# Product quarters spread over more PSUM banks, with re-paced gathers and earlier turns, in a DLRM tower kernel

A Trainium2 kernel in raw Bass, reviewed for correctness before it was run.

## The reference

~~~python
import numpy as np
import jax
import jax.numpy as jnp
def _softmax(x, axis=-1):
    return jax.nn.softmax(x, axis=axis)
def _gelu(x):
    return jax.nn.gelu(x, approximate=True)
def _silu(x):
    return jax.nn.silu(x)
def _sigmoid(x):
    return jax.nn.sigmoid(x)
def _layernorm(x, axis=-1, eps=1e-05):
    m = jnp.mean(x, axis=axis, keepdims=True)
    v = jnp.var(x, axis=axis, keepdims=True)
    return (x - m) / jnp.sqrt(v + eps)
def _scatter_add(tgt, idx, src, axis=0):
    return tgt.at[idx].add(src)
def _segment_sum(src, seg, n):
    return jax.ops.segment_sum(src, seg, n)
kernel_name = 'mk_dlrm_tower_d1_rec_r8_ae8f63'
def setup_inputs(seed: int=0):
    np.random.seed(seed)
    _w = jnp.asarray
    def _rec_inputs():
        import jax
        import jax.numpy as jnp
        _tk = jax.random.key(seed)
        dense_ctx = jax.random.normal(jax.random.fold_in(_tk, 190), (512, 16), jnp.float32)
        ids = jnp.stack([jax.random.randint(jax.random.fold_in(_tk, 200 + f), (512,), 0, v, jnp.int32) for f, v in enumerate([1000, 125000, 12500, 1000, 12500, 1250, 1000, 12500, 1250, 1000, 1250, 1250, 12500, 12500, 1000, 12500, 1250, 1000, 1250, 12500, 1000, 1000, 12500, 1000, 1000, 1000, 1000])], axis=1)
        tbl_0 = 0.05 * jax.random.normal(jax.random.fold_in(_tk, 500 + 0), (1000, 128), jnp.float32)
        tbl_1 = 0.05 * jax.random.normal(jax.random.fold_in(_tk, 500 + 1), (125000, 128), jnp.float32)
        tbl_2 = 0.05 * jax.random.normal(jax.random.fold_in(_tk, 500 + 2), (12500, 128), jnp.float32)
        tbl_3 = 0.05 * jax.random.normal(jax.random.fold_in(_tk, 500 + 3), (1000, 128), jnp.float32)
        tbl_4 = 0.05 * jax.random.normal(jax.random.fold_in(_tk, 500 + 4), (12500, 128), jnp.float32)
        tbl_5 = 0.05 * jax.random.normal(jax.random.fold_in(_tk, 500 + 5), (1250, 128), jnp.float32)
        tbl_6 = 0.05 * jax.random.normal(jax.random.fold_in(_tk, 500 + 6), (1000, 128), jnp.float32)
        tbl_7 = 0.05 * jax.random.normal(jax.random.fold_in(_tk, 500 + 7), (12500, 128), jnp.float32)
        tbl_8 = 0.05 * jax.random.normal(jax.random.fold_in(_tk, 500 + 8), (1250, 128), jnp.float32)
        tbl_9 = 0.05 * jax.random.normal(jax.random.fold_in(_tk, 500 + 9), (1000, 128), jnp.float32)
        tbl_10 = 0.05 * jax.random.normal(jax.random.fold_in(_tk, 500 + 10), (1250, 128), jnp.float32)
        tbl_11 = 0.05 * jax.random.normal(jax.random.fold_in(_tk, 500 + 11), (1250, 128), jnp.float32)
        tbl_12 = 0.05 * jax.random.normal(jax.random.fold_in(_tk, 500 + 12), (12500, 128), jnp.float32)
        tbl_13 = 0.05 * jax.random.normal(jax.random.fold_in(_tk, 500 + 13), (12500, 128), jnp.float32)
        tbl_14 = 0.05 * jax.random.normal(jax.random.fold_in(_tk, 500 + 14), (1000, 128), jnp.float32)
        tbl_15 = 0.05 * jax.random.normal(jax.random.fold_in(_tk, 500 + 15), (12500, 128), jnp.float32)
        tbl_16 = 0.05 * jax.random.normal(jax.random.fold_in(_tk, 500 + 16), (1250, 128), jnp.float32)
        tbl_17 = 0.05 * jax.random.normal(jax.random.fold_in(_tk, 500 + 17), (1000, 128), jnp.float32)
        tbl_18 = 0.05 * jax.random.normal(jax.random.fold_in(_tk, 500 + 18), (1250, 128), jnp.float32)
        tbl_19 = 0.05 * jax.random.normal(jax.random.fold_in(_tk, 500 + 19), (12500, 128), jnp.float32)
        tbl_20 = 0.05 * jax.random.normal(jax.random.fold_in(_tk, 500 + 20), (1000, 128), jnp.float32)
        tbl_21 = 0.05 * jax.random.normal(jax.random.fold_in(_tk, 500 + 21), (1000, 128), jnp.float32)
        tbl_22 = 0.05 * jax.random.normal(jax.random.fold_in(_tk, 500 + 22), (12500, 128), jnp.float32)
        tbl_23 = 0.05 * jax.random.normal(jax.random.fold_in(_tk, 500 + 23), (1000, 128), jnp.float32)
        tbl_24 = 0.05 * jax.random.normal(jax.random.fold_in(_tk, 500 + 24), (1000, 128), jnp.float32)
        tbl_25 = 0.05 * jax.random.normal(jax.random.fold_in(_tk, 500 + 25), (1000, 128), jnp.float32)
        tbl_26 = 0.05 * jax.random.normal(jax.random.fold_in(_tk, 500 + 26), (1000, 128), jnp.float32)
        _rk = jax.random.fold_in(_tk, 7)
        W_top1 = 0.0521996 * jax.random.normal(jax.random.fold_in(_tk, 801), (367, 512), jnp.float32)
        W_top2 = 0.0441942 * jax.random.normal(jax.random.fold_in(_tk, 802), (512, 256), jnp.float32)
        W_top3 = 0.0625 * jax.random.normal(jax.random.fold_in(_tk, 803), (256, 1), jnp.float32)
        b_top1 = jnp.zeros((512,), jnp.float32)
        b_top2 = jnp.zeros((256,), jnp.float32)
        return (dense_ctx, ids, tbl_0, tbl_1, tbl_2, tbl_3, tbl_4, tbl_5, tbl_6, tbl_7, tbl_8, tbl_9, tbl_10, tbl_11, tbl_12, tbl_13, tbl_14, tbl_15, tbl_16, tbl_17, tbl_18, tbl_19, tbl_20, tbl_21, tbl_22, tbl_23, tbl_24, tbl_25, tbl_26, W_top1, b_top1, W_top2, b_top2, W_top3)
    dense_ctx, ids, tbl_0, tbl_1, tbl_2, tbl_3, tbl_4, tbl_5, tbl_6, tbl_7, tbl_8, tbl_9, tbl_10, tbl_11, tbl_12, tbl_13, tbl_14, tbl_15, tbl_16, tbl_17, tbl_18, tbl_19, tbl_20, tbl_21, tbl_22, tbl_23, tbl_24, tbl_25, tbl_26, W_top1, b_top1, W_top2, b_top2, W_top3 = _rec_inputs()
    def _L0_rec_setup():
        import jax, jax.numpy as jnp
        import numpy as np
        B, F, D = (2048, 27, 128)
        _TRIL_I, _TRIL_J = np.tril_indices(F, k=-1)
        key = jax.random.key(seed)
        features = jax.random.normal(key, (B, F, D), dtype=jnp.float32)
        return {'features': features}
    _L0_rec_all = _L0_rec_setup()
    _L0_rec_in = {k: v for k, v in _L0_rec_all.items() if k in ()}
    del _L0_rec_all
    return {'dense_ctx': dense_ctx, 'ids': ids, 'tbl_0': tbl_0, 'tbl_1': tbl_1, 'tbl_2': tbl_2, 'tbl_3': tbl_3, 'tbl_4': tbl_4, 'tbl_5': tbl_5, 'tbl_6': tbl_6, 'tbl_7': tbl_7, 'tbl_8': tbl_8, 'tbl_9': tbl_9, 'tbl_10': tbl_10, 'tbl_11': tbl_11, 'tbl_12': tbl_12, 'tbl_13': tbl_13, 'tbl_14': tbl_14, 'tbl_15': tbl_15, 'tbl_16': tbl_16, 'tbl_17': tbl_17, 'tbl_18': tbl_18, 'tbl_19': tbl_19, 'tbl_20': tbl_20, 'tbl_21': tbl_21, 'tbl_22': tbl_22, 'tbl_23': tbl_23, 'tbl_24': tbl_24, 'tbl_25': tbl_25, 'tbl_26': tbl_26, 'W_top1': W_top1, 'b_top1': b_top1, 'W_top2': W_top2, 'b_top2': b_top2, 'W_top3': W_top3}
def reference(dense_ctx, ids, tbl_0, tbl_1, tbl_2, tbl_3, tbl_4, tbl_5, tbl_6, tbl_7, tbl_8, tbl_9, tbl_10, tbl_11, tbl_12, tbl_13, tbl_14, tbl_15, tbl_16, tbl_17, tbl_18, tbl_19, tbl_20, tbl_21, tbl_22, tbl_23, tbl_24, tbl_25, tbl_26, W_top1, b_top1, W_top2, b_top2, W_top3):
    import jax
    import jax.numpy as jnp
    def _L0_rec_ref(features):
        import jax, jax.numpy as jnp
        import numpy as np
        B, F, D = (2048, 27, 128)
        _TRIL_I, _TRIL_J = np.tril_indices(F, k=-1)
        xactions = jnp.einsum('bfd,bgd->bfg', features, features)
        activations = xactions[:, _TRIL_I, _TRIL_J]
        return activations
    e = jnp.stack([tbl_0[ids[:, 0]], tbl_1[ids[:, 1]], tbl_2[ids[:, 2]], tbl_3[ids[:, 3]], tbl_4[ids[:, 4]], tbl_5[ids[:, 5]], tbl_6[ids[:, 6]], tbl_7[ids[:, 7]], tbl_8[ids[:, 8]], tbl_9[ids[:, 9]], tbl_10[ids[:, 10]], tbl_11[ids[:, 11]], tbl_12[ids[:, 12]], tbl_13[ids[:, 13]], tbl_14[ids[:, 14]], tbl_15[ids[:, 15]], tbl_16[ids[:, 16]], tbl_17[ids[:, 17]], tbl_18[ids[:, 18]], tbl_19[ids[:, 19]], tbl_20[ids[:, 20]], tbl_21[ids[:, 21]], tbl_22[ids[:, 22]], tbl_23[ids[:, 23]], tbl_24[ids[:, 24]], tbl_25[ids[:, 25]], tbl_26[ids[:, 26]]], axis=1)
    z = _L0_rec_ref(e)
    z = z.reshape(z.shape[0], -1)
    h = jnp.concatenate([z, dense_ctx], axis=1)
    h = jnp.maximum(h @ W_top1 + b_top1, 0.0)
    h = jnp.maximum(h @ W_top2 + b_top2, 0.0)
    y = h @ W_top3
    return y
_drawn_inputs = setup_inputs
def setup_inputs(seed=0):
    import zlib
    import numpy as np
    out = dict(_drawn_inputs(seed))
    spreads = {'b_top1': (0.0, 0.1), 'b_top2': (0.0, 0.1)}
    factors = {}
    for name, (base, spread) in spreads.items():
        noise = np.random.default_rng([zlib.crc32(name.encode()), seed]).standard_normal(out[name].shape)
        drawn = base * np.exp(spread * noise) if base else spread * noise
        out[name] = jnp.asarray(drawn.astype(out[name].dtype))
    for name, factor in factors.items():
        out[name] = (out[name] * factor).astype(out[name].dtype)
    return out
~~~

## The kernel before

This version passed the check below.

~~~python
from contextlib import ExitStack
from itertools import accumulate
import concourse.bass as bass
from concourse import mybir
F32 = mybir.dt.float32
F32R = mybir.dt.float32r
F16 = mybir.dt.float16
I32 = mybir.dt.int32
U32 = mybir.dt.uint32
ALU = mybir.AluOpType
ACT = mybir.ActivationFunctionType
P = 128
DMA = 16
FEATURES = 27
D = 128
LOOKED = [0, 3, 6, 9, 14, 17, 20, 21, 23, 24, 25, 26]
GATHERED = [[1, 2, 4, 5], [7, 8, 10, 11], [12, 13, 15, 16], [18, 19, 22]]
FEATURE_AT = [*LOOKED, *(f for group in GATHERED for f in group)]
N_LOOK = len(LOOKED)
CHUNKS = [8] * N_LOOK
CHUNK_AT = [0, *accumulate(CHUNKS)]
CHUNKS_MOST = max(CHUNKS)
N_GATHER = FEATURES - N_LOOK
GROUPS = len(GATHERED)
TILES = 4
TURNS = TILES * GROUPS
RING = 2
HIGHS = 3
TABLES = 6
ROWS = 3
WARM = 8
COMPARED = [n - 1 for n in CHUNKS]
COMPARED_AT = [0, *accumulate(COMPARED)]
VOCAB_AT = [0] * N_LOOK
ONEHOTS = 10
SLOTS = 32
WEIGHTS = 2 * SLOTS
SIDE = FEATURES
QUARTERS = 4
STEPS = 8
SET = 7
LAID = 5 * SET * SLOTS
SETS = (0, SET, 2 * SET, 3 * SET)
PARTS = [(0, 2), (2, 3), (3, 4)]
WIDEST = 2 * P
CHUNKS_BEFORE = {n: min(CHUNK_AT[N_LOOK], 5 * n // 2 - 20) for n in range(9, 44)}
QUARTERS_BEFORE = {n: min(8, n - 43) for n in range(44, TILES * N_GATHER)}
def pairs_in_order():
    yield [(i, j) for i in range(2 * SET, FEATURES) for j in range(2 * SET)]
    yield [(s + i, s + j) for s in (SET, 3 * SET) for i in range(SET) for j in range(-SET, 0)]
    yield [(s + i, s + j) for s in SETS for i in (4, 5, 6) for j in (0, 1, 2, 3)]
    yield [(s + i, s + j) for s in SETS for i in (2, 3) for j in (0, 1)]
    yield [(s + 6, s + j) for s in SETS for j in (4, 5)]
    yield [(s + 2 * i + 1, s + 2 * i) for s in SETS for i in range(3)]
def turned_by_dve(n):
    return n >= 3 * GROUPS and n % 2 == 0
def turned_before(n, dve):
    return sum(turned_by_dve(x) == dve for x in range(n))
def build(nc, dense_ctx, ids_rows, ids_look, looked, tables, W_top1, b_top1, W_top2, b_top2, W_top3, y):
    batch, n_dense = dense_ctx.shape
    n_in, n_h1 = W_top1.shape
    n_h2 = W_top2.shape[1]
    ends = list(accumulate(len(x) for x in pairs_in_order()))
    starts = [0, *ends[:-1]]
    pairs = ends[-1]
    k1 = [(k, min(P, n_in - k)) for k in range(0, n_in, P)]
    m1, m2 = n_h1 // P, n_h2 // P
    half1 = m1 // 2
    parts = [(a * P, b * P) for a, b in PARTS]
    assert n_in == pairs + n_dense and m2 == 2 and m1 == 4 and batch == TILES * P
    with ExitStack() as ctx:
        def sb(name, shape, dt=F32):
            return ctx.enter_context(nc.sbuf_tensor(name, shape, dt))
        def ps(name, shape):
            return ctx.enter_context(nc.psum_tensor(name, shape, F32))
        def sem(name):
            return ctx.enter_context(nc.semaphore(name))
        ident = sb("ident", [P, P])
        vocab_col = sb("vocab_col", [P, 8], I32)
        vocab = sb("vocab", [P, 8])
        ids_all = sb("ids_all", [P, TILES, FEATURES], I32)
        early = sb("early", [P, TABLES * CHUNKS_MOST * D])
        ids_row = sb("ids_row", [P, ROWS, batch], I32)
        high = sb("high", [P, HIGHS, CHUNKS_MOST, D], F32R)
        low = sb("low", [P, RING, CHUNKS_MOST, D], F32R)
        onehot = sb("onehot", [P, ONEHOTS, batch], F32R)
        distance = sb("distance", [P, batch], F16)
        X = sb("X", [P, 2, N_GATHER, D])
        ET = sb("ET", [P, batch, SLOTS])
        Z = sb("Z", [P, TILES, len(k1) * P])
        ZT = sb("ZT", [P, len(k1), batch])
        h1T = sb("h1T", [P, m1, WIDEST])
        h2T = sb("h2T", [P, m2, WIDEST])
        w1 = sb("w1", [P, len(k1), n_h1])
        w2 = sb("w2", [P, m1, n_h2])
        w3 = sb("w3", [P, m2])
        b1 = sb("b1", [P, m1])
        b2 = sb("b2", [P, m2])
        y_sb = sb("y_sb", [1, batch])
        ps_l = [ps(f"ps_l{i}", [P, 512]) for i in range(2)]
        ps_z = ps("ps_z", [P, 512])
        ps_fill = ps("ps_fill", [P, P])
        ps_x = [ps(f"ps_x{i}", [P, 4, P]) for i in range(2)]
        ps_g = [ps(f"ps_g{i}", [P, 512]) for i in range(2)]
        ps_parts = [ps_l, ps_l, [bank[:, :, :].rearrange("p a b -> p (a b)") for bank in ps_x]]
        tbl = early[:, :].rearrange("v (f x) -> v f x", f=TABLES)
        G = early[:, 0:TILES * SIDE * 32].rearrange("j (t i p) -> j t i p", t=TILES, i=SIDE)
        L = early[:, TILES * SIDE * 32:TILES * SIDE * 32 + RING * LAID].rearrange("p (t x) -> p t x", t=RING)
        ident_zero, ident_ready = sem("ident_zero"), sem("ident_ready")
        numbered, vocab_ready = sem("numbered"), sem("vocab_ready")
        ids_in, row_in = sem("ids_in"), [sem(f"row_in{b}") for b in range(ROWS)]
        high_ready, low_ready = sem("high_ready"), sem("low_ready")
        tbl_in, half_in = [sem(f"tbl_in{f}") for f in range(N_LOOK)], [sem(f"half_in{h}") for h in range(2)]
        onehot_ready, distance_ready, onehot_act = sem("onehot_ready"), sem("distance_ready"), sem("onehot_act")
        chunk_done, et_l = sem("chunk_done"), sem("et_l")
        edge_ready = sem("edge_ready")
        x_in = [[sem(f"x_in{b}{g}") for g in range(GROUPS)] for b in range(2)]
        turned = sem("turned")
        et_x_dve, et_x_act = sem("et_x_dve"), sem("et_x_act")
        dense_in, w1_in, w2_in, small_in = sem("dense_in"), sem("w1_in"), sem("w2_in"), sem("small_in")
        dots, g_dve, g_act = sem("dots"), sem("g_dve"), sem("g_act")
        g_dve_whole, g_act_whole = sem("g_dve_whole"), sem("g_act_whole")
        z_laid, z_dve, z_act = sem("z_laid"), sem("z_dve"), sem("z_act")
        z_turned, zt_kept = sem("z_turned"), sem("zt_kept")
        h1_done, h1_dve, h1_act = sem("h1_done"), sem("h1_dve"), sem("h1_act")
        h2_done, h2_dve, h2_act = sem("h2_done"), sem("h2_dve"), sem("h2_act")
        y_done, y_kept, y_out = sem("y_done"), sem("y_kept"), sem("y_out")
        def half(whole, h):
            n = CHUNKS[0] * D // 2
            return whole[:, h * n:(h + 1) * n]
        def parts_ready(f):
            return f + 2
        block = ctx.enter_context(nc.Block())
        @block.sync
        def _(sp):
            def load_row(f):
                if f >= ROWS:
                    sp.wait_ge(onehot_ready, COMPARED_AT[f - ROWS + 1])
                    sp.wait_ge(onehot_act, f - ROWS + 1)
                sp.dma_start(ids_row[:, f % ROWS, :], ids_look[f, :, :]).then_inc(row_in[f % ROWS], DMA)
            def load_table(f):
                if f >= TABLES:
                    sp.wait_ge(low_ready, parts_ready(f - TABLES))
                sp.dma_start(tbl[:, f % TABLES, 0:CHUNKS[f] * D], looked[f][:, :]).then_inc(tbl_in[f], DMA)
            def load_small():
                with nc.allow_non_contiguous_dma(reason="biases and W_top3, one value per partition"):
                    sp.dma_start(b1[:, :], b_top1.rearrange("(m p) -> p m", p=P)).then_inc(small_in, DMA)
                    sp.dma_start(b2[:, :], b_top2.rearrange("(m p) -> p m", p=P)).then_inc(small_in, DMA)
                    sp.dma_start(w3[:, :], W_top3.rearrange("(m p) o -> p (m o)", p=P)).then_inc(small_in, DMA)
            def load_w1(c):
                k, kn = k1[c]
                sp.dma_start(w1[0:kn, c, :], W_top1[k:k + kn, :]).then_inc(w1_in, DMA)
            def load_w2(h):
                rows = W_top2.rearrange("(c p) n -> p c n", p=P)
                sp.dma_start(w2[:, 2 * h:2 * h + 2, :], rows[:, 2 * h:2 * h + 2, :]).then_inc(w2_in, DMA)
            sp.dma_start(ids_all[:, :, :], ids_rows.rearrange("(t p) f -> p t f", t=TILES)).then_inc(ids_in, DMA)
            for h in range(2):
                sp.dma_start(half(tbl[:, 0, :], h), half(looked[0], h)).then_inc(half_in[h], DMA)
            sp.wait_ge(half_in[0], DMA)
            load_row(1)
            load_table(1)
            load_row(2)
            load_table(2)
            for f in range(3, N_LOOK):
                load_row(f)
                load_table(f)
                if f == 4:
                    load_small()
                if f == 5:
                    sp.dma_start(Z[:, :, pairs:n_in], dense_ctx.rearrange("(t p) c -> p t c", t=TILES)).then_inc(dense_in, DMA)
                if 6 <= f < 6 + len(k1):
                    load_w1(f - 6)
                if 9 <= f < 9 + 2:
                    load_w2(f - 9)
            sp.wait_ge(y_kept, len(PARTS))
            sp.dma_start(y.rearrange("b o -> o b"), y_sb[:, :]).then_inc(y_out, DMA)
            sp.wait_ge(y_out, DMA)
        @block.gpsimd
        def _(pool):
            pool.memset(ident[:, :], 0.0).then_inc(ident_zero, 1)
            pool.iota(vocab_col[:, 0:8], pattern=[[1, 8]], base=0, channel_multiplier=8).then_inc(numbered, 1)
            pool.wait_ge(ident_zero, 1)
            pool.affine_select(out=ident[:, :], in_=ident[:, :], compare_op=ALU.not_equal, fill=1.0,
                               base=0, pattern=[[-1, P]], channel_multiplier=1).then_inc(ident_ready, 1)
            pool.wait_ge(ids_in, DMA)
            for t in range(TILES):
                at = 0
                for g, group in enumerate(GATHERED):
                    if t >= 2:
                        pool.wait_ge(turned, (t - 2) * GROUPS + g + 1)
                    for f in group:
                        n = t * N_GATHER + at
                        if n in CHUNKS_BEFORE:
                            pool.wait_ge(chunk_done, CHUNKS_BEFORE[n])
                        if n in QUARTERS_BEFORE:
                            pool.wait_ge(dots, QUARTERS_BEFORE[n])
                        pool.indirect_dma_start(
                            out=X[:, t % 2, at, :], out_offset=None, in_=tables[f][:, :],
                            in_offset=bass.IndirectOffsetOnAxis(ap=ids_all[:, t, f:f + 1].bitcast(U32), axis=0),
                        ).then_inc(x_in[t % 2][g], DMA)
                        at += 1
        @block.tensor
        def _(pe):
            def look_up(f):
                if f:
                    pe.wait_ge(high_ready, parts_ready(f))
                    pe.wait_ge(low_ready, parts_ready(f))
                if f >= 2:
                    pe.wait_ge(et_l, f - 1)
                for c in range(CHUNKS[f]):
                    at = CHUNK_AT[f] + c
                    if f == 0 and c % (CHUNKS[0] // 2) == 0:
                        pe.wait_ge(high_ready, 2 * c // CHUNKS[0] + 1)
                        pe.wait_ge(low_ready, 2 * c // CHUNKS[0] + 1)
                    if c < COMPARED[f]:
                        pe.wait_ge(onehot_ready, COMPARED_AT[f] + c + 1)
                    else:
                        pe.wait_ge(onehot_act, f + 1)
                    pe.matmul(ps_l[f % 2][:, 0:batch], high[:, f % HIGHS, c, :], onehot[:, at % ONEHOTS, :],
                              start=(c == 0), stop=False)
                    pe.matmul(ps_l[f % 2][:, 0:batch], low[:, f % RING, c, :], onehot[:, at % ONEHOTS, :],
                              start=False, stop=(c == CHUNKS[f] - 1)).then_inc(chunk_done, 1)
            def turn(n):
                t, g = divmod(n, GROUPS)
                size = len(GATHERED[g])
                at = sum(len(x) for x in GATHERED[:g])
                pe.wait_ge(x_in[t % 2][g], (t // 2 + 1) * DMA * size)
                if n >= 2:
                    if turned_by_dve(n - 2):
                        pe.wait_ge(et_x_dve, turned_before(n - 1, True))
                    else:
                        pe.wait_ge(et_x_act, turned_before(n - 1, False))
                for x in range(size):
                    last = pe.transpose(ps_x[n % 2][:, x, :], X[:, t % 2, at + x, :], ident[:, :])
                last.then_inc(turned, 1)
            def products(t, r):
                e = t * QUARTERS + r
                if r == 0:
                    if t == 0:
                        pe.wait_ge(et_l, N_LOOK)
                        pe.wait_ge(edge_ready, 2)
                    if turned_before((t + 1) * GROUPS, True):
                        pe.wait_ge(et_x_dve, turned_before((t + 1) * GROUPS, True))
                    pe.wait_ge(et_x_act, turned_before((t + 1) * GROUPS, False))
                if e >= 2 and e % 2 == 0:
                    pe.wait_ge(g_dve, e)
                if e >= 2 and e % 2 == 1:
                    pe.wait_ge(g_act, e - 1)
                for n in range(STEPS):
                    for h in range(2):
                        first = t * P + 64 * h + 2 * (r * STEPS + n)
                        two = ET[:, first:first + 2, :]
                        last = pe.matmul(ps_g[e % 2][64 * h:64 * h + WEIGHTS, n * 2 * SIDE:(n + 1) * 2 * SIDE],
                                         two.rearrange("d s f -> d (s f)"), two[:, :, 1:SIDE + 1],
                                         start=True, stop=True)
                last.then_inc(dots, 1)
            def fill(n):
                for _ in range(n):
                    pe.matmul(ps_fill[:, :], ident[:, :], ident[:, :], start=True, stop=True)
            def turn_z(t):
                pe.wait_ge(z_dve, 4 * (t + 1))
                pe.wait_ge(z_act, 2 * (t + 1))
                if t == 0:
                    pe.wait_ge(dense_in, DMA)
                else:
                    pe.wait_ge(zt_kept, t)
                for c, (k, kn) in enumerate(k1):
                    last = pe.transpose(ps_z[:, c * P:(c + 1) * P], Z[:, t, k:k + P], ident[:, :])
                last.then_inc(z_turned, 1)
            def first_layer(n):
                start, end = parts[n]
                w = end - start
                pe.wait_ge(zt_kept, end // P)
                if n == 0:
                    pe.wait_ge(w1_in, len(k1) * DMA)
                if n == 1:
                    pe.wait_ge(h2_act, n)
                for m in range(m1):
                    if n == 1 and m == half1:
                        pe.wait_ge(y_kept, n)
                    for c, (k, kn) in enumerate(k1):
                        last = pe.matmul(ps_parts[n][m // half1][:, (m % half1) * w:(m % half1 + 1) * w],
                                         w1[0:kn, c, m * P:(m + 1) * P], ZT[0:kn, c, start:end],
                                         start=(c == 0), stop=(c == len(k1) - 1))
                    if m % half1 == half1 - 1:
                        last.then_inc(h1_done, 1)
            def second_layer(n):
                start, end = parts[n]
                w = end - start
                if n == 0:
                    pe.wait_ge(w2_in, 2 * DMA)
                pe.wait_ge(h1_act, (n + 1) * half1)
                for m in range(m2):
                    for c in range(m1):
                        if m == 0 and c == half1:
                            pe.wait_ge(h1_dve, (n + 1) * half1)
                        last = pe.matmul(ps_parts[n][m][:, 0:w], w2[:, c, m * P:(m + 1) * P], h1T[:, c, 0:w],
                                         start=(c == 0), stop=(c == m1 - 1))
                    last.then_inc(h2_done, 1)
            def third_layer(n):
                start, end = parts[n]
                w = end - start
                if n == 0:
                    pe.wait_ge(small_in, 3 * DMA)
                pe.wait_ge(h2_act, n + 1)
                pe.wait_ge(h2_dve, n + 1)
                for c in range(m2):
                    last = pe.matmul(ps_parts[n][1][0:1, WIDEST:WIDEST + w], w3[:, c:c + 1], h2T[:, c, 0:w],
                                     start=(c == 0), stop=(c == m2 - 1))
                last.then_inc(y_done, 1)
            pe.wait_ge(ident_ready, 1)
            fill(WARM)
            look_up(0)
            look_up(1)
            turn(0)
            look_up(2)
            turn(1)
            look_up(3)
            look_up(4)
            turn(2)
            look_up(5)
            turn(3)
            look_up(6)
            look_up(7)
            turn(4)
            look_up(8)
            turn(5)
            look_up(9)
            turn(6)
            look_up(10)
            look_up(11)
            turn(7)
            fill(3)
            products(0, 0)
            products(0, 1)
            products(0, 2)
            products(0, 3)
            turn(8)
            turn(9)
            products(1, 0)
            products(1, 1)
            products(1, 2)
            products(1, 3)
            turn_z(0)
            turn(10)
            turn(11)
            products(2, 0)
            products(2, 1)
            turn_z(1)
            products(2, 2)
            products(2, 3)
            first_layer(0)
            turn(12)
            second_layer(0)
            turn_z(2)
            turn(13)
            third_layer(0)
            turn(14)
            turn(15)
            products(3, 0)
            products(3, 1)
            products(3, 2)
            products(3, 3)
            first_layer(1)
            turn_z(3)
            second_layer(1)
            first_layer(2)
            third_layer(1)
            second_layer(2)
            fill(3)
            third_layer(2)
        def et_part(n):
            t, g = divmod(n, GROUPS)
            size = len(GATHERED[g])
            at = N_LOOK + sum(len(x) for x in GATHERED[:g])
            return ET[:, t * P:(t + 1) * P, at:at + size], ps_x[n % 2][:, 0:size, :].rearrange("d f p -> d p f")
        def g_of(t, r):
            bank = ps_g[r % 2][:, 0:STEPS * 2 * SIDE].rearrange("j (p s i) -> j s i p", s=2, i=SIDE)
            return G[:, t, :, r * STEPS:(r + 1) * STEPS], bank
        def packed(t, n):
            z = Z[:, t, starts[n]:ends[n]]
            flat = L[:, t % RING, :]
            of_set = flat[:, 0:4 * SET * (SLOTS + 1)].rearrange("p (s x) -> p s x", s=4)
            of_set = of_set[:, :, 0:SET * SLOTS].rearrange("p s (i j) -> p s i j", j=SLOTS)
            if n == 0:
                rows = flat[:, 0:SIDE * SLOTS].rearrange("p (i j) -> p i j", j=SLOTS)
                return z.rearrange("p (i j) -> p i j", j=2 * SET), rows[:, 2 * SET - 1:FEATURES - 1, 0:2 * SET]
            if n == 1:
                first = (SET - 1) * SLOTS
                two = flat[:, first:first + 4 * SET * (SLOTS + 1)].rearrange("p (s x) -> p s x", s=2)
                two = two[:, :, 0:SET * SLOTS].rearrange("p s (i j) -> p s i j", j=SLOTS)
                return z.rearrange("p (s i j) -> p s i j", s=2, i=SET), two[:, :, :, 0:SET]
            if n == 2:
                return z.rearrange("p (s i j) -> p s i j", s=4, i=3), of_set[:, :, 3:6, 0:4]
            if n == 3:
                return z.rearrange("p (s i j) -> p s i j", s=4, i=2), of_set[:, :, 1:3, 0:2]
            if n == 4:
                return z.rearrange("p (s j) -> p s j", s=4), of_set[:, :, 5, 4:6]
            every_other = flat[:, 0:4 * SET * (SLOTS + 1)].rearrange("p (s x) -> p s x", s=4)
            every_other = every_other[:, :, 0:3 * 2 * (SLOTS + 1)].rearrange("p s (i x) -> p s i x", i=3)
            return z.rearrange("p (s i) -> p s i", s=4), every_other[:, :, :, 0]
        @block.vector
        def _(dve):
            def subtract(f):
                dve.wait_ge(high_ready, parts_ready(f))
                if f >= RING:
                    dve.wait_ge(chunk_done, CHUNK_AT[f - RING + 1])
                dve.tensor_tensor(low[:, f % RING, 0:CHUNKS[f], :].rearrange("v c d -> v (c d)"),
                                  tbl[:, f % TABLES, 0:CHUNKS[f] * D],
                                  high[:, f % HIGHS, 0:CHUNKS[f], :].rearrange("v c d -> v (c d)").bitcast(F32),
                                  ALU.subtract).then_inc(low_ready, 1)
            def subtract_first(h):
                dve.wait_ge(high_ready, h + 1)
                dve.tensor_tensor(half(low[:, 0, :, :].rearrange("v c d -> v (c d)"), h), half(tbl[:, 0, :], h),
                                  half(high[:, 0, :, :].rearrange("v c d -> v (c d)"), h).bitcast(F32),
                                  ALU.subtract).then_inc(low_ready, 1)
            def make_onehot(f, first, end):
                dve.wait_ge(row_in[f % ROWS], (f // ROWS + 1) * DMA)
                for c in range(first, end):
                    at = CHUNK_AT[f] + c
                    if at >= ONEHOTS:
                        dve.wait_ge(chunk_done, at - ONEHOTS + 1)
                    dve.tensor_scalar(onehot[:, at % ONEHOTS, :], ids_row[:, f % ROWS, :],
                                      vocab[:, VOCAB_AT[f] + c:VOCAB_AT[f] + c + 1], None,
                                      ALU.is_equal).then_inc(onehot_ready, 1)
            def keep_turned(n):
                dve.wait_ge(turned, n + 1)
                dve.tensor_copy(*et_part(n)).then_inc(et_x_dve, 1)
            def keep_products(t, r):
                at = (t * QUARTERS + r) // 2
                kept, bank = g_of(t, r)
                dve.wait_ge(dots, t * QUARTERS + r + 1)
                dve.tensor_copy(kept, bank[:, 0, :, :]).then_inc(g_dve_whole, 1)
                dve.wait_ge(g_dve_whole, at + 1)
                dve.tensor_copy(kept[32:64, :, :], bank[32:64, 1, :, :]).then_inc(g_dve, 1)
                dve.tensor_copy(kept[96:128, :, :], bank[96:128, 1, :, :]).then_inc(g_dve, 1)
            def lay(t):
                dve.wait_ge(g_dve, QUARTERS * (t + 1))
                dve.wait_ge(g_act, QUARTERS * (t + 1))
                if t >= RING:
                    dve.wait_ge(z_act, 2 * (t - RING + 1))
                    dve.wait_ge(z_dve, 4 * (t - RING + 1))
                dve.transpose(L[:, t % RING, 0:SIDE * SLOTS], G[:, t, :, :].rearrange("j i p -> j (i p)")) \
                   .then_inc(z_laid, 1)
            def pack(t):
                dve.wait_ge(z_laid, t + 1)
                for n in range(2, 6):
                    dve.tensor_copy(*packed(t, n)).then_inc(z_dve, 1)
            def keep_h1(n):
                w = parts[n][1] - parts[n][0]
                dve.wait_ge(h1_done, n * 2 + 2)
                if n:
                    dve.wait_ge(h2_done, m2 * n)
                for m in range(half1, m1):
                    dve.tensor_scalar(h1T[:, m, 0:w], ps_parts[n][1][:, (m - half1) * w:(m - half1 + 1) * w],
                                      b1[:, m:m + 1], 0.0, ALU.add, ALU.max).then_inc(h1_dve, 1)
            def keep_h2(n):
                w = parts[n][1] - parts[n][0]
                dve.wait_ge(h2_done, n * m2 + 2)
                if n:
                    dve.wait_ge(y_done, n)
                dve.tensor_scalar(h2T[:, 1, 0:w], ps_parts[n][1][:, 0:w], b2[:, 1:2], 0.0, ALU.add, ALU.max).then_inc(h2_dve, 1)
            def keep_y(n):
                start, end = parts[n]
                dve.wait_ge(y_done, n + 1)
                dve.tensor_copy(y_sb[:, start:end], ps_parts[n][1][0:1, WIDEST:WIDEST + end - start]).then_inc(y_kept, 1)
            dve.memset(Z[:, :, n_in:len(k1) * P], 0.0).then_inc(edge_ready, 1)
            dve.memset(ET[:, :, FEATURES:SLOTS], 0.0).then_inc(edge_ready, 1)
            dve.wait_ge(vocab_ready, 1)
            make_onehot(0, 0, 2)
            subtract_first(0)
            make_onehot(0, 2, 4)
            subtract_first(1)
            make_onehot(0, 4, COMPARED[0])
            for f in range(1, N_LOOK):
                subtract(f)
                dve.wait_ge(low_ready, parts_ready(f))
                make_onehot(f, 0, 2)
                dve.wait_ge(onehot_ready, COMPARED_AT[f] + 2)
                make_onehot(f, 2, 4)
                dve.wait_ge(onehot_ready, COMPARED_AT[f] + 4)
                make_onehot(f, 4, COMPARED[f])
            keep_products(0, 0)
            keep_products(0, 2)
            lay(0)
            pack(0)
            keep_products(1, 0)
            keep_products(1, 2)
            lay(1)
            pack(1)
            keep_products(2, 0)
            keep_products(2, 2)
            lay(2)
            pack(2)
            dve.wait_ge(small_in, 3 * DMA)
            keep_h1(0)
            keep_turned(12)
            keep_h2(0)
            keep_y(0)
            keep_turned(14)
            keep_products(3, 0)
            keep_products(3, 2)
            lay(3)
            pack(3)
            keep_h1(1)
            keep_h2(1)
            keep_h1(2)
            keep_y(1)
            keep_h2(2)
            keep_y(2)
        @block.scalar
        def _(act):
            def keep_high(f):
                act.wait_ge(tbl_in[f], DMA)
                if f >= HIGHS:
                    act.wait_ge(chunk_done, CHUNK_AT[f - HIGHS + 1])
                act.copy(high[:, f % HIGHS, 0:CHUNKS[f], :].rearrange("v c d -> v (c d)"),
                         tbl[:, f % TABLES, 0:CHUNKS[f] * D]).then_inc(high_ready, 1)
            def keep_first_high(h):
                act.wait_ge(half_in[h], DMA)
                act.copy(half(high[:, 0, :, :].rearrange("v c d -> v (c d)"), h), half(tbl[:, 0, :], h)) \
                   .then_inc(high_ready, 1)
            def last_onehot(f):
                at = CHUNK_AT[f] + COMPARED[f]
                number = VOCAB_AT[f] + COMPARED[f]
                act.wait_ge(row_in[f % ROWS], (f // ROWS + 1) * DMA)
                if f:
                    act.wait_ge(onehot_act, f)
                else:
                    act.wait_ge(vocab_ready, 1)
                act.activation(distance[:, :], ids_row[:, f % ROWS, :], ACT.Abs, bias=vocab[:, number:number + 1],
                               scale=-1.0).then_inc(distance_ready, 1)
                act.wait_ge(distance_ready, f + 1)
                if at >= ONEHOTS:
                    act.wait_ge(chunk_done, at - ONEHOTS + 1)
                act.activation(onehot[:, at % ONEHOTS, :], distance[:, :], ACT.Relu, bias=1.0, scale=-1.0) \
                   .then_inc(onehot_act, 1)
            def keep_looked_up(f):
                act.wait_ge(chunk_done, CHUNK_AT[f + 1])
                act.copy(ET[:, :, f], ps_l[f % 2][:, 0:batch]).then_inc(et_l, 1)
            def keep_turned(n):
                act.wait_ge(turned, n + 1)
                act.copy(*et_part(n)).then_inc(et_x_act, 1)
            def keep_products(t, r):
                at = (t * QUARTERS + r) // 2
                kept, bank = g_of(t, r)
                act.wait_ge(dots, t * QUARTERS + r + 1)
                act.copy(kept, bank[:, 0, :, :]).then_inc(g_act_whole, 1)
                act.wait_ge(g_act_whole, at + 1)
                act.copy(kept[32:64, :, :], bank[32:64, 1, :, :]).then_inc(g_act, 1)
                act.copy(kept[96:128, :, :], bank[96:128, 1, :, :]).then_inc(g_act, 1)
            def pack(t):
                act.wait_ge(z_laid, t + 1)
                for n in range(2):
                    act.copy(*packed(t, n)).then_inc(z_act, 1)
            def keep_zt(t):
                act.wait_ge(z_turned, t + 1)
                act.copy(ZT[:, :, t * P:(t + 1) * P],
                         ps_z[:, 0:len(k1) * P].rearrange("z (c p) -> z c p", c=len(k1))).then_inc(zt_kept, 1)
            def keep_h1(n):
                w = parts[n][1] - parts[n][0]
                act.wait_ge(h1_done, n * 2 + 1)
                if n:
                    act.wait_ge(h2_done, m2 * n)
                for m in range(half1):
                    act.activation(h1T[:, m, 0:w], ps_parts[n][0][:, m * w:(m + 1) * w], ACT.Relu, bias=b1[:, m:m + 1]) \
                       .then_inc(h1_act, 1)
            def keep_h2(n):
                w = parts[n][1] - parts[n][0]
                act.wait_ge(h2_done, n * m2 + 1)
                if n:
                    act.wait_ge(y_done, n)
                act.activation(h2T[:, 0, 0:w], ps_parts[n][0][:, 0:w], ACT.Relu, bias=b2[:, 0:1]).then_inc(h2_act, 1)
            act.dma_start(ids_row[:, 0, :], ids_look[0, :, :]).then_inc(row_in[0], DMA)
            act.wait_ge(numbered, 1)
            act.copy(vocab[:, :], vocab_col[:, :]).then_inc(vocab_ready, 1)
            keep_first_high(0)
            keep_first_high(1)
            last_onehot(0)
            keep_high(1)
            keep_high(2)
            last_onehot(1)
            keep_looked_up(0)
            keep_high(3)
            last_onehot(2)
            keep_looked_up(1)
            keep_high(4)
            keep_turned(0)
            last_onehot(3)
            keep_looked_up(2)
            keep_high(5)
            keep_turned(1)
            last_onehot(4)
            keep_looked_up(3)
            keep_high(6)
            last_onehot(5)
            keep_looked_up(4)
            keep_high(7)
            keep_turned(2)
            last_onehot(6)
            keep_looked_up(5)
            keep_high(8)
            keep_turned(3)
            last_onehot(7)
            keep_looked_up(6)
            keep_high(9)
            last_onehot(8)
            keep_looked_up(7)
            keep_high(10)
            keep_turned(4)
            last_onehot(9)
            keep_looked_up(8)
            keep_high(11)
            keep_turned(5)
            last_onehot(10)
            keep_looked_up(9)
            keep_turned(6)
            last_onehot(11)
            keep_looked_up(10)
            keep_looked_up(11)
            keep_turned(7)
            keep_products(0, 1)
            keep_products(0, 3)
            pack(0)
            keep_turned(8)
            keep_turned(9)
            keep_products(1, 1)
            keep_products(1, 3)
            keep_zt(0)
            keep_turned(10)
            keep_turned(11)
            pack(1)
            keep_products(2, 1)
            keep_zt(1)
            keep_products(2, 3)
            pack(2)
            act.wait_ge(small_in, 3 * DMA)
            keep_h1(0)
            keep_h2(0)
            keep_zt(2)
            keep_turned(13)
            keep_turned(15)
            keep_products(3, 1)
            keep_products(3, 3)
            keep_h1(1)
            pack(3)
            keep_zt(3)
            keep_h2(1)
            keep_h1(2)
            keep_h2(2)
def kernel(**inputs):
    import numpy as np
    import concourse.bacc as bacc
    from concourse import mybir
    from concourse.bass_utils import run_bass_kernel_spmd
    nc = bacc.Bacc("TRN2", target_bir_lowering=False, num_devices=1)
    arrays, aps = {}, {}
    def give(name, value):
        value = np.ascontiguousarray(value)
        arrays[f"in_{name}"] = value
        aps[name] = nc.dram_tensor(f"in_{name}", value.shape, mybir.dt.from_np(value.dtype),
                                   kind="ExternalInput").ap()
        return aps[name]
    ids = np.asarray(inputs["ids"])
    batch = ids.shape[0]
    order = [32 * (2 * (p // 64) + p % 2) + p % 64 // 2 for p in range(P)]
    placed = ids.reshape(TILES, P, FEATURES)[:, order].reshape(batch, FEATURES)
    W1 = np.asarray(inputs["W_top1"])
    pairs = [pair for part in pairs_in_order() for pair in part]
    given = FEATURES * (FEATURES - 1) // 2
    W1_laid = np.zeros((len(pairs) + W1.shape[0] - given, W1.shape[1]), W1.dtype)
    for n, (i, j) in enumerate(pairs):
        if i < FEATURES:
            a, b = max(FEATURE_AT[i], FEATURE_AT[j]), min(FEATURE_AT[i], FEATURE_AT[j])
            W1_laid[n] = W1[a * (a - 1) // 2 + b]
    W1_laid[len(pairs):] = W1[given:]
    looked = []
    for f, chunks in zip(LOOKED, CHUNKS):
        table = np.asarray(inputs[f"tbl_{f}"])
        assert table.shape[0] <= P * chunks
        whole = np.zeros((P * chunks, D), np.float32)
        whole[:table.shape[0]] = table
        looked.append(give(f"tbl_{f}", whole.reshape(P, chunks * D)))
    tables = {f: give(f"tbl_{f}", inputs[f"tbl_{f}"]) for group in GATHERED for f in group}
    y = nc.dram_tensor("out_y", (batch, 1), mybir.dt.float32, kind="ExternalOutput").ap()
    build(nc, give("dense_ctx", inputs["dense_ctx"]), give("ids", placed),
          give("ids_look", np.repeat(placed[:, LOOKED].T[:, None], P, axis=1)), looked, tables,
          give("W_top1", W1_laid), give("b_top1", inputs["b_top1"]), give("W_top2", inputs["W_top2"]),
          give("b_top2", inputs["b_top2"]), give("W_top3", inputs["W_top3"]), y)
    result = run_bass_kernel_spmd(nc, [arrays], core_ids=[0])
    return result.results[0]["out_y"]
~~~

## The change

The change keeps the TensorEngine from waiting on PSUM evacuation. The four product quarters of a tile rotate over `ps_g`, the idle lookup banks `ps_l` and, for the last tile, `ps_fill`. Gathers are paced by `onehot_ready`, `chunk_done` and `dots`, so their descriptor work falls into chosen slots. The last seven gathers are spaced by a small Pool memset. Several turns move earlier on TensorE and ScalarE, and the first loads and first one-hots are reordered for a faster start.

~~~diff
--- before.py
+++ after.py
@@ -42,10 +42,12 @@
 LAID = 5 * SET * SLOTS
 SETS = (0, SET, 2 * SET, 3 * SET)
 PARTS = [(0, 2), (2, 3), (3, 4)]
 WIDEST = 2 * P
-CHUNKS_BEFORE = {n: min(CHUNK_AT[N_LOOK], 5 * n // 2 - 20) for n in range(9, 44)}
-QUARTERS_BEFORE = {n: min(8, n - 43) for n in range(44, TILES * N_GATHER)}
+ONEHOTS_BEFORE = {n: min(COMPARED_AT[N_LOOK], (7 * n - 18) // 3) for n in range(4, 40)}
+CHUNKS_BEFORE = {n: CHUNK_AT[N_LOOK] - 9 + 3 * (n - 40) for n in range(40, 43)}
+LAYERS_FROM = 52
+QUARTERS_BEFORE = {n: n - 42 if n < LAYERS_FROM else 3 * QUARTERS for n in range(43, LAYERS_FROM + 1)}
 def pairs_in_order():
     yield [(i, j) for i in range(2 * SET, FEATURES) for j in range(2 * SET)]
     yield [(s + i, s + j) for s in (SET, 3 * SET) for i in range(SET) for j in range(-SET, 0)]
     yield [(s + i, s + j) for s in SETS for i in (4, 5, 6) for j in (0, 1, 2, 3)]
@@ -96,13 +98,15 @@
         w3 = sb("w3", [P, m2])
         b1 = sb("b1", [P, m1])
         b2 = sb("b2", [P, m2])
         y_sb = sb("y_sb", [1, batch])
+        space = sb("space", [P, P])
         ps_l = [ps(f"ps_l{i}", [P, 512]) for i in range(2)]
         ps_z = ps("ps_z", [P, 512])
-        ps_fill = ps("ps_fill", [P, P])
+        ps_fill = ps("ps_fill", [P, 512])
         ps_x = [ps(f"ps_x{i}", [P, 4, P]) for i in range(2)]
         ps_g = [ps(f"ps_g{i}", [P, 512]) for i in range(2)]
+        ps_quarters = [[*ps_g, *ps_l], [*ps_g, *ps_l], [*ps_l, *ps_g], [*ps_g, ps_fill, ps_g[0]]]
         ps_parts = [ps_l, ps_l, [bank[:, :, :].rearrange("p a b -> p (a b)") for bank in ps_x]]
         tbl = early[:, :].rearrange("v (f x) -> v f x", f=TABLES)
         G = early[:, 0:TILES * SIDE * 32].rearrange("j (t i p) -> j t i p", t=TILES, i=SIDE)
         L = early[:, TILES * SIDE * 32:TILES * SIDE * 32 + RING * LAID].rearrange("p (t x) -> p t x", t=RING)
@@ -152,14 +156,14 @@
                 sp.dma_start(w1[0:kn, c, :], W_top1[k:k + kn, :]).then_inc(w1_in, DMA)
             def load_w2(h):
                 rows = W_top2.rearrange("(c p) n -> p c n", p=P)
                 sp.dma_start(w2[:, 2 * h:2 * h + 2, :], rows[:, 2 * h:2 * h + 2, :]).then_inc(w2_in, DMA)
+            sp.dma_start(half(tbl[:, 0, :], 0), half(looked[0], 0)).then_inc(half_in[0], DMA)
             sp.dma_start(ids_all[:, :, :], ids_rows.rearrange("(t p) f -> p t f", t=TILES)).then_inc(ids_in, DMA)
-            for h in range(2):
-                sp.dma_start(half(tbl[:, 0, :], h), half(looked[0], h)).then_inc(half_in[h], DMA)
-            sp.wait_ge(half_in[0], DMA)
+            sp.dma_start(half(tbl[:, 0, :], 1), half(looked[0], 1)).then_inc(half_in[1], DMA)
+            sp.wait_ge(ids_in, DMA)
+            load_table(1)
             load_row(1)
-            load_table(1)
             load_row(2)
             load_table(2)
             for f in range(3, N_LOOK):
                 load_row(f)
@@ -189,12 +193,16 @@
                     if t >= 2:
                         pool.wait_ge(turned, (t - 2) * GROUPS + g + 1)
                     for f in group:
                         n = t * N_GATHER + at
+                        if n in ONEHOTS_BEFORE:
+                            pool.wait_ge(onehot_ready, ONEHOTS_BEFORE[n])
                         if n in CHUNKS_BEFORE:
                             pool.wait_ge(chunk_done, CHUNKS_BEFORE[n])
                         if n in QUARTERS_BEFORE:
                             pool.wait_ge(dots, QUARTERS_BEFORE[n])
+                        if n > LAYERS_FROM:
+                            pool.memset(space[:, :], 0.0)
                         pool.indirect_dma_start(
                             out=X[:, t % 2, at, :], out_offset=None, in_=tables[f][:, :],
                             in_offset=bass.IndirectOffsetOnAxis(ap=ids_all[:, t, f:f + 1].bitcast(U32), axis=0),
                         ).then_inc(x_in[t % 2][g], DMA)
@@ -233,31 +241,36 @@
                 for x in range(size):
                     last = pe.transpose(ps_x[n % 2][:, x, :], X[:, t % 2, at + x, :], ident[:, :])
                 last.then_inc(turned, 1)
             def products(t, r):
-                e = t * QUARTERS + r
                 if r == 0:
                     if t == 0:
                         pe.wait_ge(et_l, N_LOOK)
                         pe.wait_ge(edge_ready, 2)
                     if turned_before((t + 1) * GROUPS, True):
                         pe.wait_ge(et_x_dve, turned_before((t + 1) * GROUPS, True))
                     pe.wait_ge(et_x_act, turned_before((t + 1) * GROUPS, False))
-                if e >= 2 and e % 2 == 0:
-                    pe.wait_ge(g_dve, e)
-                if e >= 2 and e % 2 == 1:
-                    pe.wait_ge(g_act, e - 1)
+                if t == 1 and r % 2 == 0:
+                    pe.wait_ge(g_dve, r + 2)
+                if t == 1 and r % 2 == 1:
+                    pe.wait_ge(g_act, r + 1)
+                if t >= 2 and r == 0:
+                    pe.wait_ge(g_dve, QUARTERS * t)
+                if t >= 2 and r == 1:
+                    pe.wait_ge(g_act, QUARTERS * t)
+                if t == 3 and r == 3:
+                    pe.wait_ge(g_dve, QUARTERS * t + 2)
                 for n in range(STEPS):
                     for h in range(2):
                         first = t * P + 64 * h + 2 * (r * STEPS + n)
                         two = ET[:, first:first + 2, :]
-                        last = pe.matmul(ps_g[e % 2][64 * h:64 * h + WEIGHTS, n * 2 * SIDE:(n + 1) * 2 * SIDE],
+                        last = pe.matmul(ps_quarters[t][r][64 * h:64 * h + WEIGHTS, n * 2 * SIDE:(n + 1) * 2 * SIDE],
                                          two.rearrange("d s f -> d (s f)"), two[:, :, 1:SIDE + 1],
                                          start=True, stop=True)
                 last.then_inc(dots, 1)
             def fill(n):
                 for _ in range(n):
-                    pe.matmul(ps_fill[:, :], ident[:, :], ident[:, :], start=True, stop=True)
+                    pe.matmul(ps_fill[:, 0:P], ident[:, :], ident[:, :], start=True, stop=True)
             def turn_z(t):
                 pe.wait_ge(z_dve, 4 * (t + 1))
                 pe.wait_ge(z_act, 2 * (t + 1))
                 if t == 0:
@@ -275,8 +288,12 @@
                     pe.wait_ge(w1_in, len(k1) * DMA)
                 if n == 1:
                     pe.wait_ge(h2_act, n)
                 for m in range(m1):
+                    if n == 0 and m == 0:
+                        pe.wait_ge(g_dve, 2 * QUARTERS + 2)
+                    if n == 0 and m == half1:
+                        pe.wait_ge(g_act, 2 * QUARTERS + 2)
                     if n == 1 and m == half1:
                         pe.wait_ge(y_kept, n)
                     for c, (k, kn) in enumerate(k1):
                         last = pe.matmul(ps_parts[n][m // half1][:, (m % half1) * w:(m % half1 + 1) * w],
@@ -320,35 +337,35 @@
             turn(2)
             look_up(5)
             turn(3)
             look_up(6)
+            turn(4)
             look_up(7)
-            turn(4)
             look_up(8)
             turn(5)
             look_up(9)
             turn(6)
             look_up(10)
+            turn(7)
             look_up(11)
-            turn(7)
+            turn(8)
             fill(3)
             products(0, 0)
             products(0, 1)
             products(0, 2)
             products(0, 3)
-            turn(8)
             turn(9)
             products(1, 0)
             products(1, 1)
             products(1, 2)
+            turn(10)
+            turn(11)
             products(1, 3)
             turn_z(0)
-            turn(10)
-            turn(11)
             products(2, 0)
             products(2, 1)
+            products(2, 2)
             turn_z(1)
-            products(2, 2)
             products(2, 3)
             first_layer(0)
             turn(12)
             second_layer(0)
@@ -374,9 +391,9 @@
             size = len(GATHERED[g])
             at = N_LOOK + sum(len(x) for x in GATHERED[:g])
             return ET[:, t * P:(t + 1) * P, at:at + size], ps_x[n % 2][:, 0:size, :].rearrange("d f p -> d p f")
         def g_of(t, r):
-            bank = ps_g[r % 2][:, 0:STEPS * 2 * SIDE].rearrange("j (p s i) -> j s i p", s=2, i=SIDE)
+            bank = ps_quarters[t][r][:, 0:STEPS * 2 * SIDE].rearrange("j (p s i) -> j s i p", s=2, i=SIDE)
             return G[:, t, :, r * STEPS:(r + 1) * STEPS], bank
         def packed(t, n):
             z = Z[:, t, starts[n]:ends[n]]
             flat = L[:, t % RING, :]
@@ -466,13 +483,12 @@
                 dve.tensor_copy(y_sb[:, start:end], ps_parts[n][1][0:1, WIDEST:WIDEST + end - start]).then_inc(y_kept, 1)
             dve.memset(Z[:, :, n_in:len(k1) * P], 0.0).then_inc(edge_ready, 1)
             dve.memset(ET[:, :, FEATURES:SLOTS], 0.0).then_inc(edge_ready, 1)
             dve.wait_ge(vocab_ready, 1)
-            make_onehot(0, 0, 2)
+            make_onehot(0, 0, 3)
             subtract_first(0)
-            make_onehot(0, 2, 4)
             subtract_first(1)
-            make_onehot(0, 4, COMPARED[0])
+            make_onehot(0, 3, COMPARED[0])
             for f in range(1, N_LOOK):
                 subtract(f)
                 dve.wait_ge(low_ready, parts_ready(f))
                 make_onehot(f, 0, 2)
@@ -603,12 +619,12 @@
             keep_turned(3)
             last_onehot(7)
             keep_looked_up(6)
             keep_high(9)
+            keep_turned(4)
             last_onehot(8)
             keep_looked_up(7)
             keep_high(10)
-            keep_turned(4)
             last_onehot(9)
             keep_looked_up(8)
             keep_high(11)
             keep_turned(5)
@@ -616,20 +632,20 @@
             keep_looked_up(9)
             keep_turned(6)
             last_onehot(11)
             keep_looked_up(10)
+            keep_turned(7)
             keep_looked_up(11)
-            keep_turned(7)
+            keep_turned(8)
             keep_products(0, 1)
             keep_products(0, 3)
             pack(0)
-            keep_turned(8)
             keep_turned(9)
             keep_products(1, 1)
+            keep_turned(10)
+            keep_turned(11)
             keep_products(1, 3)
             keep_zt(0)
-            keep_turned(10)
-            keep_turned(11)
             pack(1)
             keep_products(2, 1)
             keep_zt(1)
             keep_products(2, 3)
~~~

## The check

The check is the build for the chip, then a run in the instruction-level simulator with its race detector on. The run must end, and the outputs must be finite and agree with the reference within bounds. The ways it can end:

A. it passes
B. a data race: two accesses to the same memory (SBUF, PSUM or DRAM) that nothing orders, a PSUM bank conflict among them
C. a semaphore race: a wait that different increments can meet, or an increment or clear that is not ordered with a wait and can change what the wait sees
D. deadlock or hang: instructions wait on each other for ever, whether the build finds the cycle, the simulator stops, or the run times out
E. NaN or inf turns up in an output or on the way
F. wrong values: finite, but they differ from the reference by more than the check allows
G. a read of memory that was never written or still holds another tile's data, or an access out of bounds
H. the build refuses the kernel: no space, an operand or instruction that the hardware rules do not allow, or a check of the builder such as low-precision accumulation
I. the chip stops the program with an error

## The review, before the run

**PSUM reuse, the largest change.** VectorE keeps quarters 0 and 2 and ScalarE keeps 1 and 3. `g_dve` and `g_act` each stand at 4t+2 after the first kept quarter of tile t and at 4t+4 after the second.
- t=0: r2 and r3 overwrite `ps_l`. `pe.wait_ge(et_l, N_LOOK)` puts them after the last lookup copies.
- t=1: the same banks return. The waits are `g_dve` 2, `g_act` 2, `g_dve` 4 and `g_act` 4, each naming the previous reader of that bank.
- t=2: the pairs swap. `g_dve` ≥ 8 at r0 covers `ps_l[0]` and `ps_g[0]`. `g_act` ≥ 8 at r1 covers `ps_l[1]` and `ps_g[1]`.
- t=3: both counters must reach 12. r3 takes `ps_g[0]` again after `g_dve` ≥ 14, which is `keep_products(3, 0)`.
- `first_layer(0)` writes `ps_l[0]` after `g_dve` ≥ 10 and `ps_l[1]` after `g_act` ≥ 10, which are the two tile-2 reads.
- The late `fill(3)` rewrites `ps_fill` after `turn_z(3)`, whose `z_dve` ≥ 16 follows the VectorE read of r2.

**Written extent.** Each quarter fills 8·54 = 432 columns on all 128 partitions, which is what `g_of` reads. Eight 2 KiB banks fill PSUM exactly.

**Deadlock.**
- The last gather of turn(4) is n=18. It needs `onehot_ready` 36 (f=5, c=0), hence `chunk_done` 31, and `look_up(6)` has already reached 56.
- turn(8) needs `onehot_ready` 71 and turn(9) needs 80. Both follow `look_up(11)`.
- n=40..42 need `chunk_done` 87, 90 and 93, at most 96. n=43 and 44 need `dots` 1 and 2, and turn(11) follows `dots` 7. n=52 needs 12, reached before turn(12).
- ScalarE's `keep_turned(4)`, `(7)`, `(8)`, `(10)` and `(11)` moved in step with TensorE. Each turn's wait on its n-2 copy is already served.

**Gathers.** X is reused only after `turned` ≥ (t-2)·4+g+1. `x_in` waits are 16·size, then 32·size, and the second set of increments cannot start before the first turn. The new pacing waits use counters raised by a single engine.

**Start-up.** `half_in`, `ids_in`, `tbl_in` and `row_in` stay separate semaphores. Three one-hots before both first subtractions still serve `look_up(0)` in order.

**Space and numerics.** SBUF comes to about 186 KB per partition, including `space`. Arithmetic is unchanged.

**Least trusted: `pool.memset(space[:, :], 0.0)`.** It runs for n=53..59, so seven times, over the same 512 bytes on each of 128 partitions. It carries no `then_inc`, and no wait between two of them tells Pool that the previous write landed. The waits there are on `turned`, which memset completion does not feed. The gathers signal only `x_in`, which follows the gather and not the memset.

The Trainium skill's page "GPSIMD Engine Reference" says completion gates only whoever waits on the instruction's semaphore, and does not hold back the next Pool instruction. It warns of data crossing between cores. Here each core rewrites its own 16 partitions, so silicon would keep the order, and nobody reads `space`.

The detector may be stricter. Elsewhere the kernel signals even same-engine overwrites. `keep_products` has `dve.wait_ge(g_dve_whole, at + 1)` between two overlapping VectorE writes. `lay` waits on `z_dve`. `last_onehot` waits on `onehot_act` before it rewrites `distance`. Pool's own `ident` waits on `ident_zero`. Those waits make sense if program order alone does not count. By that rule the second memset is an unordered write after write.

Every reuse between engines listed above is closed by a wait, so the forecast turns on whether the detector lets program order on Pool stand for two identical writes.

A 0.39, B 0.50, C 0.03, D 0.03, E 0.01, F 0.01, G 0.01, H 0.02, I 0.00

Forecast: B

## The result

The version failed with a data race.

~~~text
RaceCondition: Single-core race (core 0)
WRITE(space) without proper synchronization with prior op WRITE(space) which is Pool instruction #62, but this WRITE is only synchronized with Pool instructions through #8.
Prior Instruction I-338 :  PL Memset wait:S[turned]>=7 out=[dt.float32@space_set:[[128, 128], [1, 128]]] mode=Const constant=0 
Current Instruction I-342 :  PL Memset out=[dt.float32@space_set:[[128, 128], [1, 128]]] mode=Const constant=0 
~~~

## The repair

A later version passed the same check. Against the failing version:

~~~diff
--- before.py
+++ after.py
@@ -99,7 +99,7 @@
         b1 = sb("b1", [P, m1])
         b2 = sb("b2", [P, m2])
         y_sb = sb("y_sb", [1, batch])
-        space = sb("space", [P, P])
+        space = sb("space", [P, TILES * N_GATHER - LAYERS_FROM - 1, P])
         ps_l = [ps(f"ps_l{i}", [P, 512]) for i in range(2)]
         ps_z = ps("ps_z", [P, 512])
         ps_fill = ps("ps_fill", [P, 512])
@@ -201,7 +201,7 @@
                         if n in QUARTERS_BEFORE:
                             pool.wait_ge(dots, QUARTERS_BEFORE[n])
                         if n > LAYERS_FROM:
-                            pool.memset(space[:, :], 0.0)
+                            pool.memset(space[:, n - LAYERS_FROM - 1, :], 0.0)
                         pool.indirect_dma_start(
                             out=X[:, t % 2, at, :], out_offset=None, in_=tables[f][:, :],
                             in_offset=bass.IndirectOffsetOnAxis(ap=ids_all[:, t, f:f + 1].bitcast(U32), axis=0),
~~~

## Which parts matter

Each of these was run through the same check:

- only the part of the repair at lines 102 to 102 (from `space = sb("space", [P, P])`) of the failing version: failed with a data race, as before
- only the part of the repair at lines 204 to 204 (from `pool.memset(space[:, :], 0.0)`) of the failing version: was refused by the build ("IndexError: too many indices for AP: access pattern is 2-dimensional, but 3 were indexed /   line 702, in kernel: build(nc, give("dense_ctx", inputs["dense_ctx"]), give("ids", placed), /   line 182, in build: @block.gpsimd")

## Why

**The fault.** The Pool loop fills the same buffer before each of the last gathers:

`if n > LAYERS_FROM:`
`pool.memset(space[:, :], 0.0)`

`LAYERS_FROM` is 52 and `TILES * N_GATHER` is 60, so this runs for n = 53 to 59, seven times. Every run writes the whole of `space`, declared as `sb("space", [P, P])`. The memset has no `then_inc`, so it raises no semaphore on completion.

**How the message arises.** For t = 3 the groups hold n = 45–48, 49–52, 53–56 and 57–59. Before the third group Pool executes `pool.wait_ge(turned, (t - 2) * GROUPS + g + 1)`, which with g = 2 is a wait for 7. No other t and g give 7. n = 53 is in none of the three pacing tables, so the first instruction after that wait is the memset of n = 53. This matches the prior instruction in the report, which carries `wait:S[turned]>=7`.

The current instruction, I-342, is a memset with no wait. In code order the next memset is that of n = 54, in the same group and with no wait before it. The report does not print n, so that trip is read from the code.

The detector does not take Pool's program order as ordering for this pair. It says that the write "is only synchronized with Pool instructions through #8", while the earlier memset is #62. No semaphore is raised by the earlier memset, and there is no wait between the two memsets. The indirect gather between the two memsets signals `x_in`, which does not report the memset.

The wait for `turned` ≥ 8 before n = 57 would not have helped. That count comes from turns of tiles 0 and 1, which do not depend on these memsets.

**The repair.** The declaration becomes `[P, TILES * N_GATHER - LAYERS_FROM - 1, P]`, that is 60 − 52 − 1 = 7 planes. The memset writes plane `n - LAYERS_FROM - 1`, which is 0 to 6 for n = 53 to 59. Each plane is written exactly once and no instruction reads any of them, so no two accesses share bytes. This removes the conflict itself and does not merely hide it. The same number of memsets of the same size still spaces the gathers. The price is six more planes of 512 bytes, 3072 bytes per partition.

Both lines are needed, and the runs of parts show it. The larger declaration alone still fails with a data race, because `space[:, :]` then addresses all the planes on every trip. The new index alone is refused by the build with an IndexError, because the tensor is still two-dimensional. The repair has no other lines.

Since a later version with only these two changes passed, the other changes in the diff played no part in this failure. These are the PSUM rotation, the pacing tables, the moved turns and the start-up order.

**Not settled.** Which later pairs of memsets would have been reported after the first one is not shown. A `then_inc` on each memset with a wait before the next would also order the writes, but that was not run. Which instruction is Pool's #8 cannot be read from the message.

## On a chip

Probably no harm: every memset writes the same zeros, nothing reads `space`, and by the Trainium skill's page "GPSIMD Engine Reference" each Pool core handles its own 16 partitions and starts its share of the next instruction after finishing its share of the last. This rests on that page and the code; no chip run is shown, and the shown objection is the detector's.

## The review in hindsight

The review forecast B and named the right line. It counted seven memsets over the same bytes, noted that the memset "carries no `then_inc`", and ruled out `turned` and `x_in` as ordering.

The deciding step was reading the kernel's own habits as evidence of the detector's rule. In `keep_products`, `dve.wait_ge(g_dve_whole, at + 1)` stands between two overlapping VectorE writes. That is the same hazard on one engine, a write after a write, guarded in a version that passed.

The review still gave 0.39 to a pass, because it left open whether the detector lets program order on Pool stand for two identical writes. The message shows that here it did not: the two memsets wrote the same constant, and the second was still reported. The lengthy checks of PSUM reuse, gather counts and deadlock did not decide this outcome, and the repaired version passed with those parts unchanged.

## What to carry to other kernels

When a change adds a dummy or delay instruction on an engine other than TensorE, treat its scratch output like any other buffer: list every write to it over every trip of the loop, and find the wait or explicit drain that orders each overlapping pair. Two writes of the same constant by one engine, to bytes that nobody reads, were still reported here as a race. Here, giving each trip its own slice, which no other instruction touched, removed the conflict without a semaphore; the declaration and the index had to change together.
